# A change to a kernel

A Trainium2 kernel in raw Bass. Each change is traced through the code before it is run; then its result is given, and at the end why.

## The inputs

From the reference program:

~~~python
kernel_name = 'mk_decoder_preln_d1_seqx_r8_6e700e'
~~~

The reference program's inputs, by name, type and shape:

~~~text
x: float32 [2, 512, 128]
ctx_768: float32 [2, 77, 96]
L0_attn_W_qkv: float32 [384, 128]
L0_attn_W_o: float32 [128, 128]
L0_xattn_Wq: float32 [128, 128]
L0_xattn_bq: float32 [128]
L0_xattn_Wk: float32 [96, 128]
L0_xattn_bk: float32 [128]
L0_xattn_Wv: float32 [96, 128]
L0_xattn_bv: float32 [128]
L0_xattn_W1: float32 [128, 256]
L0_xattn_b1: float32 [256]
L0_xattn_W2: float32 [256, 128]
L0_xattn_b2: float32 [128]
L0_ffn_gate_w: float32 [128, 8]
L0_ffn_w1: float32 [8, 128, 512]
L0_ffn_w2: float32 [8, 512, 128]
~~~

## The kernel

This version passes the check below. Parts that the changes do not touch are left out, as marked.

~~~python
from contextlib import ExitStack
import numpy as np
import concourse.bass as bass
from concourse import mybir
F32 = mybir.dt.float32
BF16 = mybir.dt.bfloat16
F32R = mybir.dt.float32r
ALU = mybir.AluOpType
ACT = mybir.ActivationFunctionType
AX = mybir.AxisListType
P = 128
B, S, C, H = 2, 512, 128, 16
HD = C // H
NT = S // P
M, CT = 77, 96
MP = 80
E, CAP, FF = 8, 2 * S // 8, 512
NC = FF // P
G = 4
NG = H // G
SCALE = float(np.float32(HD ** -0.5))
EPS = 1e-5
PARTS = 3
SLOT_ROWS = PARTS * PARTS * HD
ALIBI = SLOT_ROWS
MAXROW = 96
ROWS = MAXROW + 2
VW = 32
def max_units(kind):
    if kind == "cross":
        return [(t, tuple(range(G)), M) for t in range(NT)]
    return ([(3, (h,), 4 * P) for h in range(G)] + [(2, (h,), 3 * P) for h in range(G)]
            + [(1, (0, 1), 2 * P), (1, (2, 3), 2 * P), (0, (0, 1, 2, 3), P)])
def exp_units(kind):
    if kind == "cross":
        return [(S * h, S, [(h, 0, 0, 0)]) for h in range(G)]
    units = []
    for a in (0, 2):
        for h in (a, a + 1):
            units.append((2 * S * h, S, [(h, 0, 0, 0)]))
            units.append((2 * S * h + S, S, [(h, 1, 0, 1), (h, 3, 3 * P, 3)]))
        units.append((2 * S * G + S * (a // 2), S, [(a, 2, 0, 2), (a + 1, 2, 2 * P, 2)]))
    return units
WEIGHT = {"score_slot": 0.85, "cross_slot": 0.85, "max": 0.6, "negmax": 1.0, "values": 0.9, "values_out": 0.6,
# ... lines 45 to 48 left out
VALUE_SLOTS = (2, 3, 5, 6, 7, 8, 9)
NEGROW_DELAY = 3
LEAD_UNITS = 6
def together(streams, requires, bank_users):
    clocks, places, order, done = [0.0] * len(streams), [0] * len(streams), [], {}
    holder = None
    while True:
        choice = None
        for i, stream in enumerate(streams):
            if places[i] == len(stream):
                continue
            entry = stream[places[i]][1]
            needs = requires.get(entry, [])
            if any(need not in done for need in needs):
                continue
            if holder and holder[0] != i and entry and entry[0] in bank_users["all"]:
                continue
            at = max([clocks[i]] + [done[need] for need in needs])
            if choice is None or at < choice[0]:
                choice = (at, i)
        if choice is None:
            break
        at, i = choice
        weight, entry = streams[i][places[i]]
        places[i] += 1
        clocks[i] = at + weight
        if entry:
            order.append(entry)
            done[entry] = clocks[i]
            if holder and holder[0] == i and entry[0] == holder[1]:
                holder = None
            if entry[0] in bank_users["held"]:
                holder = (i, bank_users["held"][entry[0]])
    assert all(p == len(stream) for p, stream in zip(places, streams))
    return order
def schedule():
    def weigh(*entries):
        return [(WEIGHT[entry[0]], entry) for entry in entries]
    def maxima(n):
        return weigh(*[("max", n, i) for i in range(len(max_units(KIND(n))))])
    def finish(n):
        return weigh(*[("values", n, j) for j in range(NT if KIND(n) == "self" else 1)], ("values_out", n)) \
            + [(WEIGHT["pause"], None)] + weigh(("output", n))
    def step(n, ahead=(), lead=0):
        entries = []
        add = entries.append
        slot = WEIGHT["score_slot" if KIND(n) == "self" else "cross_slot"]
        exp = [("scores", n, i) for i in range(len(exp_units(KIND(n))))]
        mx = [("max", m, i) for m in ahead for i in range(len(max_units(KIND(m))))][lead:]
        n_slots = max(len(exp), len(mx))
        chunks = [entry for _, entry in finish(n - 1)] if n not in FIRST else []
        for i in range(n_slots):
            if i < len(exp):
                add((slot, exp[i]))
            for _ in range(-(-len(mx) // (n_slots - i))):
                add((0 if i < len(exp) else slot, mx.pop(0)))
                m, last = entries[-1][1][1:]
                if last == len(max_units(KIND(m))) - 1:
                    add((0, ("negmax", m)))
                    pending.append([m, NEGROW_DELAY if KIND(n) == "self" else 1])
            if pending:
                pending[0][1] -= 1
                if pending[0][1] < 0:
                    add((0, ("negrow", pending.pop(0)[0])))
            if chunks and (i in VALUE_SLOTS if n_slots > 6 else i >= 1):
                add((0, chunks.pop(0)))
        entries.extend((slot / 2, c) for c in chunks)
        return entries
    def tail(b):
        return weigh(("onT", b), ("residual", b), ("sum", b), ("norm", b), ("xnT", 1, b), ("q2", b), ("q2parts", b),
                     ("q2read", b))
    def mlp(b):
        return weigh(("onT", B + b), ("hidden", b, 0), ("hidden", b, 1), ("mlp", b), ("sum", B + b),
                     ("norm", B + b), ("xnT", 2, b), ("gate", b), ("probs", b), ("choice", b))
    def selection(b):
        return weigh(*[("top", b, r) for r in range(ROUNDS)], ("slots", b), ("slotsT", b))
    def experts(b):
        first, last = b * E, (b + 1) * E
        entries = [("choose", first), ("gather", first), ("turn", first), ("choose", first + 1)]
        for k in range(first, last):
            entries.append(("experts_hidden", k))
            if k + 1 < last:
                entries.append(("gather", k + 1))
            if k + 2 < last:
                entries.append(("choose", k + 2))
            entries.append(("experts_out", k))
            if k > first:
                entries.append(("combine", k - 1))
            if k + 1 < last:
                entries.append(("turn", k + 1))
        entries += [("combine", last - 1), ("combined", b)]
        return [(WEIGHT["expert"], entry) for entry in entries]
    def beginning(n):
        return maxima(n) + weigh(("negmax", n)) + [(0, ("negrow", n))]
    pending = []
    attention = maxima(0) + weigh(("negmax", 0)) + maxima(1)[0:LEAD_UNITS]
    attention.insert(3 - LEAD_UNITS, (0, ("negrow", 0)))
    attention += step(0, [1, 2], LEAD_UNITS) + weigh(("context_keys",))
    for n in range(1, 2 * NG - 2):
        attention += step(n, [n + 2])
    attention += step(6) + step(7, [8, 9]) + step(8, [10]) + step(9, [11]) + step(10) + step(11) + finish(11)
    attention += beginning(12) + beginning(13) + step(12, [14]) + step(13, [15]) + step(14) + step(15) + finish(15)
    chains = [tail(b) + mlp(b) + selection(b) + weigh(("finish", b)) for b in range(B)]
    requires = {("onT", 0): [("output", 3)], ("onT", 1): [("output", 7)], ("max", 8, 0): [("q2read", 0)],
                ("max", 12, 0): [("q2read", 1)], ("onT", 2): [("output", 11), ("q2parts", 1)],
                ("onT", 3): [("output", 15), ("choice", 0)], ("weights", 0): [("output", 7)],
                ("choose", 0): [("slotsT", 0)], ("choose", E): [("slotsT", 1)],
                ("finish", 0): [("combined", 0)], ("finish", 1): [("combined", 1)],
                ("experts_hidden", 0): [("weights", 3)]}
    bank_users = {"held": {"residual": "sum", "mlp": "sum", "q2": "q2parts"},
                  "all": ("onT", "residual", "xnT", "q2", "hidden", "mlp", "gate", "choice", "slotsT", "finish")}
    return together([attention + experts(0) + experts(1)] + chains + [weigh(*[("weights", i) for i in range(4)])],
                    requires, bank_users)
GROUPS = [("self", b, g) for b in range(B) for g in range(NG)] + [("cross", b, g) for b in range(B) for g in range(NG)]
NGR = len(GROUPS)
ROUNDS = CAP // 8
FIRST = (0, 12)
def KIND(n):
    return GROUPS[n][0]
MX_FIRST, ST_FIRST = [0], [0]
for _kind, _, _ in GROUPS:
    MX_FIRST.append(MX_FIRST[-1] + len(max_units(_kind)))
    ST_FIRST.append(ST_FIRST[-1] + len(exp_units(_kind)))
def play(handlers):
    for what, *args in schedule():
        if what in handlers:
            handlers[what](*args)
def split(engine, link, parts, value, rest):
    link(engine.tensor_copy(parts[:, 0], value))
    link(engine.tensor_tensor(rest, value, parts[:, 0], ALU.subtract))
    link(engine.tensor_copy(parts[:, 1], rest))
    return engine.tensor_tensor(parts[:, 2], rest, parts[:, 1], ALU.subtract)
def decoder_block(nc, x, first, ctxw, late, rows, k_fixed, q_fixed, k2_fixed, mw1, mw2, out):
    MXB, STB = 3, 2
    ctx = ExitStack()
    with ctx:
        def sb(name, shape, dt=F32):
            return ctx.enter_context(nc.sbuf_tensor(name, shape, dt))
        def sem(name):
            return ctx.enter_context(nc.semaphore(name))
        def cut(tile, *widths):
            at, res = 0, []
            for w in widths:
                res.append(tile[:, at:at + w])
                at += w
            return res
        ps = [ctx.enter_context(nc.psum_tensor(f"bank{i}", [P, 512], F32)) for i in range(8)]
        mx_banks = [ps[2], ps[3], ps[7]]
        st_banks = [ps[4], ps[5]]
        pv_bank, tp_bank, tail_bank = ps[0], ps[1], ps[6]
        gather_banks, hid_banks, turn_bank, y_bank, comb_bank = [ps[2], ps[3]], [ps[5], ps[1]], ps[4], ps[7], ps[0]
        x_sb = sb("x_sb", [P, B, NT, C])
        xn = sb("xn", [P, B, NT, C])
        xnT = sb("xnT", [P, B, S])
        stats = sb("stats", [P, NT, 6])
        mv = sb("mv", [P, B * NT, 2])
# ... lines 205 to 225 left out
        V2s = sb("V2s", [M, B, H, VW])
        prob = [sb(f"prob{i}", [P, 5 * 2 * S]) for i in range(2)]
        nmax = [sb(f"nmax{i}", [P, NT, G]) for i in range(2)]
        nmp = [sb(f"nmp{i}", [P, NT, 2, G], BF16) for i in range(2)]
# ... lines 230 to 232 left out
        on = [sb(f"on{b}", [P, NT, C]) for b in range(B)]
        onT = [sb(f"onT{b}", [P, S]) for b in range(B)]
        mw1_sb = Ks[0][:].rearrange("p h s -> p (h s)").bitcast(F32).rearrange("p (e f) -> p e f", e=E)
        mw2_sb = Ks[1][:].rearrange("p h s -> p (h s)").bitcast(F32).rearrange("p (e c n) -> p e c n", e=E, c=NC)
        q32 = [Qs[b][:].rearrange("p h s -> p (h s)").bitcast(F32) for b in range(B)]
        h1 = [q32[b][:, 0:2 * S].rearrange("p (j s) -> p j s", j=2) for b in range(B)]
        work, sel, slot = ([q32[b][0:E, i * S:(i + 1) * S] for b in range(B)] for i in (2, 3, 4))
        ones = sb("ones", [E, S])
        top8 = sb("top8", [E, 8])
        gmax = sb("gmax", [P, NT])
        gsum = sb("gsum", [P, NT])
        pr = [sb(f"pr{b}", [P, NT, E]) for b in range(B)]
        pr_rest = sb("pr_rest", [P, NT, E])
        prs = [sb(f"prs{b}", [P, PARTS, NT, E], BF16) for b in range(B)]
        xns = [sb(f"xns{b}", [P, PARTS, NT, C], BF16) for b in range(B)]
        onehot = [sb(f"onehot{i}", [P, NT, CAP], BF16) for i in range(2)]
        scatter = [sb(f"scatter{i}", [P, S], F32R) for i in range(2)]
        ys = [sb(f"ys{i}", [P, 2, C], F32R) for i in range(2)]
        slT = [sb(f"slT{b}", [P, NT, E]) for b in range(B)]
        pslot = [sb(f"pslot{i}", [P, 1]) for i in range(2)]
        combT = [oT[b] for b in range(B)]
        hidden = [prob[0][:, i * S:(i + 1) * S] for i in range(2)]
        xin = [prob[1][:, i * CAP:(i + 1) * CAP] for i in range(2)]
        q_scr = [nc.dram_tensor(f"q_scr{i}", (PARTS, HD * H, S), BF16, kind="Internal").ap() for i in range(2 * B)]
        k_scr = [nc.dram_tensor(f"k_scr{b}", (PARTS, HD * H, S), BF16, kind="Internal").ap() for b in range(B)]
        k2_scr = nc.dram_tensor("k2_scr", (PARTS, HD * H, B * MP), BF16, kind="Internal").ap()
        s_x = [sem(f"s_x{b}") for b in range(B)]
        s_first = sem("s_first")
        s_ctxw = sem("s_ctxw")
        s_late = sem("s_late")
        s_moew = sem("s_moew")
        s_const = sem("s_const")
        s_fixed = [sem(f"s_fixed{b}") for b in range(B)]
        s_fixed2 = sem("s_fixed2")
        s_vpad = sem("s_vpad")
        s_dve = sem("s_dve")
        s_pool = sem("s_pool")
        s_identb = sem("s_identb")
        s_var = sem("s_var")
        s_rstd = sem("s_rstd")
        s_xn = sem("s_xn")
        s_centred = sem("s_centred")
# ... lines 275 to 321 left out
        s_slT = sem("s_slT")
        s_onehot = sem("s_onehot")
        s_gather = sem("s_gather")
        s_xin = sem("s_xin")
        s_pslot = sem("s_pslot")
        s_turn = sem("s_turn")
        s_scatter = sem("s_scatter")
        s_hid = sem("s_hid")
        s_gelu = sem("s_gelu")
        s_yp = sem("s_yp")
        s_yhi = sem("s_yhi")
        s_y = sem("s_y")
# ... lines 334 to 341 left out
        def _(sp):
            ROWS_OF_PART = PARTS * HD
            HALF = H // 2
            def write_q(i):
                sp.wait_ge(s_qparts, i + 1)
                sp.dma_start(q_scr[i].rearrange("p c s -> c p s"), qparts[i % 2][:]).then_inc(s_qscr, 16)
            def read_q(i, b):
                sp.wait_ge(s_qscr, 16 * (i + 1))
                if i >= B:
                    sp.wait_ge(s_st, ST_FIRST[NG * (b + 1)])
                for half in range(2):
                    for p in range(PARTS):
                        src = q_scr[i][p].rearrange("(d h) s -> d h s", d=HD)[:, HALF * half:HALF * (half + 1)]
                        src = src.rearrange("d h s -> d (h s)").unsqueeze(0).to_broadcast([PARTS, HD, HALF * S])
                        dst = Qs[b][ROWS_OF_PART * p:ROWS_OF_PART * (p + 1), HALF * half:HALF * (half + 1)]
                        sp.dma_start(dst.rearrange("p h s -> p (h s)"), src).then_inc(s_qstack[i][half], 16)
            def write_k(i, scr, width):
                sp.wait_ge(s_kparts[i], 1)
                sp.dma_start(scr.rearrange("p c s -> c p s"), kparts[i % 2][:, :, 0:width]).then_inc(s_kscr, 16)
            def read_k(i, tile, scr):
                sp.wait_ge(s_kscr, 16 * (i + 1))
                src = scr.rearrange("p (d h) s -> (p d) h s", d=HD)
                for half in range(2):
                    heads = slice(HALF * half, HALF * (half + 1))
                    for r in range(PARTS):
                        sp.dma_start(tile[ROWS_OF_PART * r:ROWS_OF_PART * (r + 1), heads], src[:, heads])\
                            .then_inc(s_kstack[i][half], 16)
# ... lines 369 to 386 left out
            read_k(1, Ks[1], k_scr[1])
            def negmax(n):
                kind, b, g = GROUPS[n]
                sp.wait_ge(s_nmT, n + 1)
                sp.dma_start(Qs[b][MAXROW:ROWS, G * g:G * g + G], nmT[n % 2][:]).then_inc(s_nmrow[n % 2], 16)
            def context_keys():
                sp.dma_start(K2s[SLOT_ROWS:ROWS], k2_fixed).then_inc(s_fixed2, 16)
                write_k(2, k2_scr, B * MP)
                read_k(2, K2s, k2_scr)
            def weights(i):
                if i == 0:
                    sp.wait_ge(s_st, ST_FIRST[B * NG])
                tile, src = ((mw1_sb, mw1), (mw2_sb, mw2))[i // 2]
                half = slice(i % 2 * (E // 2), (i % 2 + 1) * (E // 2))
                sp.dma_start(tile[:, half], src[:, half]).then_inc(s_moew, 16)
            def finish(b):
                sp.wait_ge(s_fin, b + 1)
                sp.dma_start(out.rearrange("b (t p) c -> p b t c", p=P)[:, b], x_sb[:, b]).then_inc(s_out, 16)
# ... lines 405 to 409 left out
        def _(pool):
            links = 0
            def link(ins):
                nonlocal links
                links += 1
                ins.then_inc(s_pool, 1)
                pool.wait_ge(s_pool, links)
            def rstd_of(n, b):
                pool.wait_ge(s_var, n + 1)
                pool.tensor_tensor(rstd[:, NT * b:NT * b + NT], veps[:, NT * b:NT * b + NT], neghalf[:],
                                   ALU.pow).then_inc(s_rstd, 1)
            link(pool.memset(neghalf[:], -0.5))
            pool.memset(V2s[:], 0.0).then_inc(s_vpad, 1)
            pool.memset(Vs[0][:], 0.0).then_inc(s_vpad, 1)
            rstd_of(0, 0)
            link(pool.memset(maskb[:], 0.0))
            pool.affine_select(out=maskb[:], in_=maskb[:], compare_op=ALU.is_ge, fill=-1e30, base=0,
                               pattern=[[-1, P]], channel_multiplier=1).then_inc(s_const, 1)
            pool.wait_ge(s_vpad, 2)
            pool.memset(V2s[:, :, :, HD:HD + 1], 1.0).then_inc(s_vpad, 1)
            pool.memset(Vs[0][:, :, :, HD:HD + 1], 1.0).then_inc(s_vpad, 1)
            rstd_of(1, 1)
            pool.memset(Vs[1][:], 0.0).then_inc(s_vpad, 1)
            pool.wait_ge(s_vpad, 5)
            pool.memset(Vs[1][:, :, :, HD:HD + 1], 1.0).then_inc(s_vpad, 1)
            for i, width in ((1, S), (2, B * MP)):
                pool.wait_ge(s_kfull, i + 1)
                if i == 2:
                    pool.wait_ge(s_kscr, 16)
                split(pool, link, kparts[i % 2][:, :, 0:width], full[2][:, 0:width], rest[2][:, 0:width])\
                    .then_inc(s_kparts[i], 1)
                pool.wait_ge(s_kparts[i], 1)
            link(pool.memset(ones[:], 1.0))
            def scores(n, i):
                if KIND(n) == "cross":
                    return
                at, width, blocks = exp_units("self")[i]
                pool.wait_ge(s_exp, ST_FIRST[n] + i + 1)
                nb = len(blocks)
                if nb == 1:
                    v = prob[n % 2][:, at:at + P].unsqueeze(1)
                else:
                    step = blocks[1][2]
                    v = prob[n % 2][:, at:at + S].rearrange("p (n s) -> p n s", s=P)[:, 0:step // P + 1:step // P, :]
                pool.affine_select(out=v, in_=v, compare_op=ALU.is_ge, fill=0.0, base=0,
                                   pattern=[[0, nb], [1, P]], channel_multiplier=-1).then_inc(s_causal, 1)
            def reciprocal_deviation(i):
                b = i % B
                rstd_of(B + i, b)
                if i < B:
                    if i == 0:
                        pool.wait_ge(s_late, 32)
                    pool.wait_ge(s_centred, i + 1)
                    pool.tensor_tensor(x_sb[:, b], x_sb[:, b], b2_sb.unsqueeze(1).to_broadcast([P, NT, C]), ALU.add)\
                        .then_inc(s_b2, 1)
            def split_tokens(ln, b):
                if ln == 2:
                    pool.wait_ge(s_norm, B + b + 1)
                    split(pool, link, xns[b], xn[:, b], rest[2][:].rearrange("p (t c) -> p t c", t=NT))\
                        .then_inc(s_xns, 1)
            def split_probs(b):
                pool.wait_ge(s_pr, b + 1)
                split(pool, link, prs[b], pr[b][:], pr_rest[:]).then_inc(s_prs, 1)
            play({"scores": scores, "xnT": split_tokens, "choice": split_probs,
                  "norm": reciprocal_deviation})
        @block.scalar
        def _(act):
            def copy_xnT(i, b, bank):
                act.wait_ge(s_xnTp, i + 1)
                act.copy(xnT[:, b], bank[:]).then_inc(s_xnT, 1)
            def copy_values(b):
                act.wait_ge(s_vp, b + 1)
                act.wait_ge(s_vpad, 4 + 2 * b)
                act.copy(Vs[b][:, :, :, 0:HD], v_banks[b][:].rearrange("p (t h d) -> p t h d", t=NT, d=HD))\
                    .then_inc(s_v, 1)
            def scale_queries(b):
                act.wait_ge(s_qp, b + 1)
                act.activation(full[3 * b][:], q_banks[b][:], ACT.Copy, scale=SCALE).then_inc(s_qfull, 1)
            def copy_keys(i, width):
                act.wait_ge(s_kp, i + 1)
                if i == 2:
                    act.wait_ge(s_kparts[1], 1)
                if i < B:
                    act.copy(full[1 + i][:, 0:width], k_banks[i][:, 0:width]).then_inc(s_kfull, 1)
                else:
                    act.activation(full[2][:, 0:width], k_banks[i][:, 0:width], ACT.Identity, bias=bk_sb[:, 0:1])\
                        .then_inc(s_kfull, 1)
# ... lines 497 to 502 left out
            for b in range(B):
                act.copy(V2s[:, b, :, 0:HD], v_banks[2][0:M, b * C:(b + 1) * C].rearrange("p (h d) -> p h d", d=HD))\
                    .then_inc(s_v, 1)
            act.wait_ge(s_late, 32)
            copy_keys(2, B * MP)
            def negmax_out(n):
                act.wait_ge(s_nmTp, n + 1)
                if n >= 2:
                    act.wait_ge(s_nmrow[n % 2], 16 * (n // 2))
                act.copy(nmT[n % 2][:], tp_bank[:].bitcast(BF16)[0:2 * G, 0:S]).then_inc(s_nmT, 1)
            def scores(n, i):
                rows = P if KIND(n) == "self" else M
                at, width, blocks = exp_units(KIND(n))[i]
                seq = ST_FIRST[n] + i
                act.wait_ge(s_st, seq + 1)
                if n >= 2:
                    act.wait_ge(s_pv, n - 1)
                act.activation(prob[n % 2][0:rows, at:at + width], st_banks[seq % STB][0:rows, 0:width],
                               ACT.Exp).then_inc(s_exp, 1)
            def values_out(n):
                act.wait_ge(s_pv, n + 1)
                if n >= 2:
                    act.wait_ge(s_oTp, n - 1)
                act.copy(oT[n % 2][:], pv_bank[:]).then_inc(s_oT, 1)
            def scale_tokens(i):
                b = i % B
                act.wait_ge(s_centred, i + 1)
                act.wait_ge(s_rstd, B + i + 1)
                for t in range(NT):
                    ins = act.activation(xn[:, b, t], xn[:, b, t], ACT.Copy, scale=rstd[:, NT * b + t:NT * b + t + 1])
                ins.then_inc(s_norm, 1)
            def hidden_mlp(b, j):
                act.wait_ge(s_h1p, 2 * b + j + 1)
                act.activation(h1[b][:, j], tail_bank[:], ACT.Relu, bias=b1_sb[:, j:j + 1]).then_inc(s_h1, 1)
            def gate(b):
                act.wait_ge(s_gz, b + 1)
                act.activation(pr[b][:], pr[b][:], ACT.Exp).then_inc(s_gexp, 1)
            def turn(k):
                act.wait_ge(s_turn, k + 1)
                if k >= 2:
                    act.wait_ge(s_comb, k - 1)
                act.copy(scatter[k % 2][:], turn_bank[:].bitcast(BF16)[:, 0:S]).then_inc(s_scatter, 1)
            def experts_hidden(k):
                act.wait_ge(s_hid, k + 1)
                if k >= 2:
                    act.wait_ge(s_yp, k - 1)
                act.activation(hidden[k % 2], hid_banks[k % 2][:], ACT.Gelu).then_inc(s_gelu, 1)
            def experts_out(k):
                act.wait_ge(s_yp, k + 1)
                act.wait_ge(s_pslot, k + 1)
                if k >= 2:
                    act.wait_ge(s_comb, k - 1)
                act.activation(ys[k % 2][:, 0], y_bank[:, 0:C], ACT.Copy, scale=pslot[k % 2][:, 0:1])\
                    .then_inc(s_yhi, 1)
            def gathered(b):
                act.wait_ge(s_comb, E * (b + 1))
                act.copy(combT[b][:], comb_bank[:]).then_inc(s_combT, 1)
            play({"negrow": negmax_out, "norm": scale_tokens, "combined": gathered, "scores": scores, "values_out": values_out,
                  "xnT": lambda ln, b: copy_xnT(B * ln + b, b, tail_bank), "hidden": hidden_mlp, "gate": gate,
                  "turn": turn, "experts_hidden": experts_hidden, "experts_out": experts_out})
        @block.vector
        def _(dve):
            links = 0
            def link(ins):
                nonlocal links
                links += 1
                ins.then_inc(s_dve, 1)
                dve.wait_ge(s_dve, links)
            def statistics(b):
                for t in range(NT):
                    ins = dve.bn_stats(stats[:, t], x_sb[:, b, t])
                link(ins)
                for t in range(NT):
                    ins = dve.bn_aggr(mv[:, NT * b + t], stats[:, t])
                link(ins)
                dve.tensor_scalar(veps[:, NT * b:NT * b + NT], mv[:, NT * b:NT * b + NT, 1], EPS, None, ALU.add)\
                    .then_inc(s_var, 1)
            def normalise_tokens(n, b):
                dve.wait_ge(s_rstd, n + 1)
                for t in range(NT):
                    i = NT * b + t
                    ins = dve.tensor_scalar(xn[:, b, t], x_sb[:, b, t], mv[:, i, 0:1], rstd[:, i:i + 1],
                                            ALU.subtract, ALU.mult)
                ins.then_inc(s_xn, 1)
                dve.wait_ge(s_xn, n + 1)
            def split_queries(i, value):
                if i >= B:
                    dve.wait_ge(s_qscr, 16 * (i - 1))
                split(dve, link, qparts[i % 2], value, rest[0][:]).then_inc(s_qparts, 1)
            def cross_queries(b):
                dve.wait_ge(s_qp, B + b + 1)
                dve.tensor_scalar(full[0][:], tail_bank[:], bq_sb[:, 0:1], SCALE, ALU.add, ALU.mult)\
                    .then_inc(s_q2full, 1)
                dve.wait_ge(s_q2full, b + 1)
                split_queries(B + b, full[0][:])
# ... lines 598 to 615 left out
            def maxima(n, i):
                t, heads, keys = max_units(KIND(n))[i]
                seq = MX_FIRST[n] + i
                dve.wait_ge(s_mx, seq + 1)
                bank = mx_banks[seq % MXB][:, 0:len(heads) * keys].rearrange("p (h k) -> p h k", k=keys)
                dve.tensor_reduce(nmax[n % 2][:, t, heads[0]:heads[0] + len(heads)], bank, AX.X, ALU.max,
                                  negate=True).then_inc(s_mxfree, 1)
            def negmax(n):
                dve.wait_ge(s_mxfree, MX_FIRST[n + 1])
                if n >= 2:
                    dve.wait_ge(s_nmTp, n - 1)
                link(dve.tensor_copy(nmp[n % 2][:, :, 0, :], nmax[n % 2][:]))
                dve.tensor_tensor(nmp[n % 2][:, :, 1, :], nmax[n % 2][:], nmp[n % 2][:, :, 0, :], ALU.subtract)\
                    .then_inc(s_nmp, 1)
            def output(n):
                kind, b, g = GROUPS[n]
                dve.wait_ge(s_oTp, n + 1)
                tp = tp_bank[:].rearrange("p (t h w) -> p t h w", t=NT, w=VW)
                link(dve.reciprocal(rden[:], tp[:, :, :, HD]))
                w = G * HD
                o = on[b][:, :, w * g:w * g + w].rearrange("p t (h d) -> p t h d", d=HD)
                dve.tensor_tensor(o, tp[:, :, :, 0:HD], rden[:].unsqueeze(3).to_broadcast([P, NT, G, HD]),
                                  ALU.mult).then_inc(s_on, 1)
                dve.wait_ge(s_on, n + 1)
            def copy_onT(i):
                dve.wait_ge(s_onTp, i + 1)
                dve.tensor_copy(onT[i % B][:], tail_bank[:]).then_inc(s_onT, 1)
            def add_residual(i, b):
                dve.wait_ge(s_resp, i + 1)
                if i >= B:
                    dve.wait_ge(s_b2, i - B + 1)
                xb = x_sb[:, b].rearrange("p t c -> p (t c)")
                dve.tensor_tensor(xb, tail_bank[:], xb, ALU.add).then_inc(s_res, 1)
                dve.wait_ge(s_res, i + 1)
                statistics(b)
                for t in range(NT):
                    ins = dve.tensor_scalar(xn[:, b, t], x_sb[:, b, t], mv[:, NT * b + t, 0:1], None, ALU.subtract)
                ins.then_inc(s_centred, 1)
            def gate(b):
                dve.wait_ge(s_gate, b + 1)
                z = tail_bank[:, 0:NT * E].rearrange("p (n e) -> p n e", e=E)
                link(dve.tensor_reduce(gmax[:], z, AX.X, ALU.max))
                dve.tensor_tensor(pr[b][:], z, gmax[:].unsqueeze(2).to_broadcast([P, NT, E]), ALU.subtract)\
                    .then_inc(s_gz, 1)
            def probs(b):
                dve.wait_ge(s_gexp, b + 1)
                link(dve.tensor_reduce(gsum[:], pr[b][:], AX.X, ALU.add))
                link(dve.reciprocal(gsum[:], gsum[:]))
                dve.tensor_tensor(pr[b][:], pr[b][:], gsum[:].unsqueeze(2).to_broadcast([P, NT, E]), ALU.mult)\
                    .then_inc(s_pr, 1)
                dve.wait_ge(s_pr, b + 1)
            def choice(b):
                dve.wait_ge(s_prT, b + 1)
                dve.tensor_copy(work[b], tail_bank[0:E, :]).then_inc(s_work, 1)
                dve.wait_ge(s_work, b + 1)
            def top(b, r):
                link(dve.max(top8[:], work[b]))
                link(dve.match_replace(work[b], top8[:], work[b], -1.0))
            def slots(b):
                link(dve.tensor_scalar(sel[b], work[b], 0.0, None, ALU.is_lt))
                link(dve.tensor_tensor_scan(slot[b], sel[b], ones[:], 0.0, ALU.add, ALU.mult))
                dve.tensor_tensor(slot[b], slot[b], sel[b], ALU.mult).then_inc(s_slot, 1)
            def slotsT(b):
                dve.wait_ge(s_slotT, b + 1)
                dve.tensor_copy(slT[b][:], tail_bank[:, 0:NT * E].rearrange("p (t n) -> p t n", t=NT)).then_inc(s_slT, 1)
                dve.wait_ge(s_slT, b + 1)
            def choose(k):
                b, e = divmod(k, E)
                if k >= 2:
                    dve.wait_ge(s_turn, k - 1)
                dve.tensor_tensor(onehot[k % 2][:], iota_sb.unsqueeze(1).to_broadcast([P, NT, CAP]),
                                  slT[b][:, :, e:e + 1].to_broadcast([P, NT, CAP]), ALU.is_equal)\
                    .then_inc(s_onehot, 1)
            def gather(k):
                dve.wait_ge(s_gather, k + 1)
                if k >= 2:
                    dve.wait_ge(s_hid, k - 1)
                bank = gather_banks[k % 2]
                dve.tensor_copy(xin[k % 2], bank[:, 0:CAP]).then_inc(s_xin, 1)
                if k >= 2:
                    dve.wait_ge(s_y, k - 1)
                dve.tensor_reduce(pslot[k % 2][:], bank[:, CAP:CAP + PARTS], AX.X, ALU.add).then_inc(s_pslot, 1)
            def experts_out(k):
                dve.wait_ge(s_yhi, k + 1)
                dve.wait_ge(s_pslot, k + 1)
                dve.scalar_tensor_tensor(ys[k % 2][:, 1], y_bank[:, 0:C], pslot[k % 2][:, 0:1], ys[k % 2][:, 0],
                                         ALU.mult, ALU.subtract).then_inc(s_y, 1)
            def finish(b):
                dve.wait_ge(s_combTp, b + 1)
                xb = x_sb[:, b].rearrange("p t c -> p (t c)")
                dve.tensor_tensor(xb, tail_bank[:], xb, ALU.add).then_inc(s_fin, 1)
            play({"max": maxima, "negmax": negmax, "output": output, "onT": copy_onT,
                  "sum": lambda i: add_residual(i, i % B),
                  "q2parts": cross_queries,
                  "gate": gate, "probs": probs,
                  "choice": choice, "top": top, "slots": slots, "slotsT": slotsT, "choose": choose,
                  "gather": gather, "experts_out": experts_out, "finish": finish})
        @block.tensor
        def _(pe):
            def transposed(bank, tiles):
                for t in range(NT):
                    src = tiles(t)
                    ins = pe.transpose(bank[0:src.shape[1], t * P:t * P + P], src, ident_sb)
                return ins
            pe.wait_ge(s_first, 16)
            for b in range(B):
                pe.wait_ge(s_xn, b + 1)
                transposed(ps[2 + b], lambda t: xn[:, b, t]).then_inc(s_xnTp, 1)
                pe.wait_ge(s_xnT, b + 1)
                pe.matmul(k_banks[b][:], wqkvT_sb[:, C:2 * C], xnT[:, b], start=True, stop=True).then_inc(s_kp, 1)
                pe.matmul(q_banks[b][:], wqkvT_sb[:, 0:C], xnT[:, b], start=True, stop=True).then_inc(s_qp, 1)
                for t in range(NT):
                    ins = pe.matmul(v_banks[b][:, t * C:(t + 1) * C], xnT[:, b, t * P:(t + 1) * P],
                                    wqkvT_sb[:, 2 * C:3 * C], start=True, stop=True)
                ins.then_inc(s_vp, 1)
# ... lines 731 to 744 left out
            def operands(n):
                kind, b, g = GROUPS[n]
                if kind == "self":
                    return Qs[b][0:ROWS, G * g:G * g + G], Ks[b][0:ROWS, G * g:G * g + G]
                return Qs[b][0:ROWS, G * g:G * g + G], K2s[0:ROWS, G * g:G * g + G, MP * b:MP * b + M]
            def max_scores(n, i):
                kind, b, g = GROUPS[n]
# ... lines 752 to 763 left out
                if seq >= MXB:
                    pe.wait_ge(s_mxfree, seq - MXB + 1)
                bank = mx_banks[seq % MXB]
                for j, h in enumerate(heads):
                    ins = pe.matmul(bank[:, j * keys:(j + 1) * keys], q[0:MAXROW, h, t * P:(t + 1) * P],
# ... lines 769 to 773 left out
                ins.then_inc(s_mx, 1)
            def negmax(n):
                pe.wait_ge(s_nmp, n + 1)
                take("outputs", (s_nmT, n + 1))
                for t in range(NT):
                    ins = pe.transpose(tp_bank[:].bitcast(BF16)[0:2 * G, t * P:(t + 1) * P],
                                       nmp[n % 2][:, t].rearrange("p i h -> p (i h)"), identb[:])
                ins.then_inc(s_nmTp, 1)
            def scores(n, i):
                kind, b, g = GROUPS[n]
                q, k = operands(n)
# ... lines 785 to 815 left out
            users = {}
            def take(bank, user):
                if bank in users:
                    pe.wait_ge(*users[bank])
                users[bank] = user
            def output(n):
                pe.wait_ge(s_oT, n + 1)
                take("outputs", (s_on, n + 1))
                transposed(tp_bank, lambda t: oT[n % 2][:, t * P:(t + 1) * P]).then_inc(s_oTp, 1)
            def turn_on(i):
                pe.wait_ge(s_on, NG * (i + 1))
                take("tail", (s_onT, i + 1))
                transposed(tail_bank, lambda t: on[i % B][:, t]).then_inc(s_onTp, 1)
            def residual(b):
                pe.wait_ge(s_late, 32)
                pe.wait_ge(s_onT, b + 1)
                take("tail", (s_res, b + 1))
                for t in range(NT):
                    ins = pe.matmul(tail_bank[:, t * C:(t + 1) * C], onT[b][:, t * P:(t + 1) * P], woT_sb, start=True,
                                    stop=True)
                ins.then_inc(s_resp, 1)
            def turn_xn(ln, b):
                i = B * ln + b
                pe.wait_ge(s_norm, i - B + 1)
                take("tail", (s_xnT, i + 1))
                transposed(tail_bank, lambda t: xn[:, b, t]).then_inc(s_xnTp, 1)
            def q2(b):
                pe.wait_ge(s_xnT, B + b + 1)
                take("tail", (s_q2full, b + 1))
                pe.matmul(tail_bank[:], wq_sb, xnT[:, b], start=True, stop=True).then_inc(s_qp, 1)
            def hidden_mlp(b, j):
                pe.wait_ge(s_onT, B + b + 1)
                take("tail", (s_h1, 2 * b + j + 1))
                pe.matmul(tail_bank[:], w1_sb[:, j * C:(j + 1) * C], onT[b][:], start=True, stop=True).then_inc(s_h1p, 1)
            def mlp(b):
                pe.wait_ge(s_h1, 2 * b + 2)
                take("tail", (s_res, B + b + 1))
                for t in range(NT):
                    for j in range(2):
                        ins = pe.matmul(tail_bank[:, t * C:(t + 1) * C], h1[b][:, j, t * P:(t + 1) * P],
                                        w2_sb[:, j * C:(j + 1) * C], start=(j == 0), stop=(j == 1),
                                        skip_group_check=True)
                ins.then_inc(s_resp, 1)
            def gate(b):
                pe.wait_ge(s_xnT, 2 * B + b + 1)
                take("tail", (s_gz, b + 1))
                for t in range(NT):
                    ins = pe.matmul(tail_bank[:, t * E:(t + 1) * E], xnT[:, b, t * P:(t + 1) * P], gw_sb, start=True,
                                    stop=True)
                ins.then_inc(s_gate, 1)
            def choice(b):
                pe.wait_ge(s_pr, b + 1)
                take("tail", (s_work, b + 1))
                transposed(tail_bank, lambda t: pr[b][:, t]).then_inc(s_prT, 1)
            def slots(b):
                pe.wait_ge(s_slot, b + 1)
                take("tail", (s_slT, b + 1))
                for t in range(NT):
                    ins = pe.transpose(tail_bank[:, t * E:(t + 1) * E], slot[b][:, t * P:(t + 1) * P],
                                       ident_sb[0:E, 0:E])
                ins.then_inc(s_slotT, 1)
            def gather(k):
                b, e = divmod(k, E)
                pe.wait_ge(s_onehot, k + 1)
                pe.wait_ge(s_xns, b + 1)
                pe.wait_ge(s_prs, b + 1)
                if k >= 2:
                    pe.wait_ge(s_pslot, k - 1)
                bank = gather_banks[k % 2]
                for t in range(NT):
                    for i in range(PARTS):
                        pe.matmul(bank[:, 0:CAP], xns[b][:, i, t], onehot[k % 2][:, t], start=(t == 0 and i == 0),
                                  stop=(t == NT - 1 and i == PARTS - 1), skip_group_check=True)
                for t in range(NT):
                    ins = pe.matmul(bank[:, CAP:CAP + PARTS], onehot[k % 2][:, t], prs[b][:, :, t, e],
                                    start=(t == 0), stop=(t == NT - 1), skip_group_check=True)
                ins.then_inc(s_gather, 1)
            def turn(k):
                if k >= 1:
                    pe.wait_ge(s_scatter, k)
                for t in range(NT):
                    ins = pe.transpose(turn_bank[:].bitcast(BF16)[:, t * P:(t + 1) * P], onehot[k % 2][:, t],
                                       identb[:])
                ins.then_inc(s_turn, 1)
            def experts_hidden(k):
                b, e = divmod(k, E)
                if k == 0:
                    pe.wait_ge(s_moew, 64)
                pe.wait_ge(s_xin, k + 1)
                if k >= 2:
                    pe.wait_ge(s_gelu, k - 1)
                for c in range(NC):
                    ins = pe.matmul(hid_banks[k % 2][:, c * CAP:(c + 1) * CAP], mw1_sb[:, e, c * P:(c + 1) * P],
                                    xin[k % 2], start=(c == 0), stop=True, skip_group_check=True)
                ins.then_inc(s_hid, 1)
            def experts_out(k):
                b, e = divmod(k, E)
                pe.wait_ge(s_gelu, k + 1)
                if k >= 1:
                    pe.wait_ge(s_y, k)
                for c in range(NC):
                    ins = pe.matmul(y_bank[:, 0:C], hidden[k % 2][:, c * CAP:(c + 1) * CAP], mw2_sb[:, e, c],
                                    start=(c == 0), stop=(c == NC - 1))
                ins.then_inc(s_yp, 1)
            def combine(k):
                b, e = divmod(k, E)
                pe.wait_ge(s_y, k + 1)
                pe.wait_ge(s_scatter, k + 1)
                if e == 0 and b:
                    pe.wait_ge(s_combT, b)
                for i in range(2):
                    ins = pe.matmul(comb_bank[:], ys[k % 2][:, i], scatter[k % 2][:], start=(e == 0 and i == 0),
                                    stop=(e == E - 1 and i == 1))
                ins.then_inc(s_comb, 1)
            def finish(b):
                pe.wait_ge(s_combT, b + 1)
                take("tail", (s_fin, b + 1))
                transposed(tail_bank, lambda t: combT[b][:, t * P:(t + 1) * P]).then_inc(s_combTp, 1)
            play({"finish": finish, "max": max_scores, "negrow": negmax, "scores": scores, "values": values, "output": output,
                  "onT": turn_on, "residual": residual, "xnT": turn_xn, "q2": q2, "hidden": hidden_mlp, "mlp": mlp,
                  "gate": gate, "choice": choice, "slotsT": slots, "gather": gather, "turn": turn, "experts_hidden": experts_hidden,
                  "experts_out": experts_out, "combine": combine})
def bf16_parts(v):
    out = []
    for _ in range(PARTS):
        hi = (v.view(np.uint32) & np.uint32(0xFFFF0000)).view(np.float32)
        out.append((hi.view(np.uint32) >> 16).astype(np.uint16))
        v = (v - hi).astype(np.float32)
    return np.stack(out)
def fixed_rows(rows, width):
    out = np.zeros((ROWS - SLOT_ROWS, H, width), np.uint16)
    for row, bits in rows:
        out[row - SLOT_ROWS] = bits
    return out
def shape_constants():
    slopes = np.float32([(2.0 ** -0.5) ** (i + 1) for i in range(H)])
    alibi = bf16_parts(np.ascontiguousarray(-(slopes[:, None] * np.arange(S, dtype=np.float32)[None, :])))
    one = np.uint16(0x3F80)
    return {
        "k_fixed": fixed_rows([(ALIBI + i, alibi[i]) for i in range(PARTS)] + [(MAXROW, one), (MAXROW + 1, one)], S),
        "q_fixed": fixed_rows([(ALIBI + i, one) for i in range(PARTS)], S),
        "k2_fixed": fixed_rows([(MAXROW, one), (MAXROW + 1, one)], B * MP),
    }
def kernel(x, ctx_768, L0_attn_W_qkv, L0_attn_W_o, L0_xattn_Wq, L0_xattn_bq, L0_xattn_Wk, L0_xattn_bk,
# ... lines 960 to 964 left out
    def channel_first(w):
        return w.reshape(w.shape[0], H, HD).transpose(0, 2, 1).reshape(w.shape[0], C)
    wqkvT = a(L0_attn_W_qkv).T
    padded = np.zeros((CT, B, MP), np.float32)
# ... lines 969 to 987 left out
    for name, v in data.items():
        v = np.ascontiguousarray(v)
        arrays[f"in_{name}"] = v
        t = nc.dram_tensor(f"in_{name}", v.shape, mybir.dt.from_np(v.dtype), kind="ExternalInput").ap()
        args[name] = t.bitcast(BF16) if v.dtype == np.uint16 else t
    out = nc.dram_tensor("out", (B, S, C), F32, kind="ExternalOutput").ap()
# ... lines 994 to 997 left out
~~~

## The check

Each version is built for the chip and then run in the instruction-level simulator with its race detector on. The run must end, and the outputs must be finite and agree with the reference within bounds. A version can fail by a data race, a semaphore race, a deadlock, NaN or inf, wrong values, a read of memory that it has not written, or a refusal by the build. The simulator fills memory that was never written with NaN and refuses most reads of bytes that still belong to an earlier tile.

## Change 1, to the kernel above

~~~diff
--- before.py
+++ after.py
@@ -146,23 +146,28 @@
     attention += step(0, [1, 2], LEAD_UNITS) + weigh(("context_keys",))
     for n in range(1, 2 * NG - 2):
         attention += step(n, [n + 2])
-    attention += step(6) + step(7, [8, 9]) + step(8, [10]) + step(9, [11]) + step(10) + step(11) + finish(11)
-    attention += beginning(12) + beginning(13) + step(12, [14]) + step(13, [15]) + step(14) + step(15) + finish(15)
+    attention += step(6) + step(7) + finish(7)
+    for n in (8, 12):
+        attention += step(n, [n + 2]) + step(n + 1, [n + 3]) + step(n + 2) + step(n + 3) + finish(n + 3)
     chains = [tail(b) + mlp(b) + selection(b) + weigh(("finish", b)) for b in range(B)]
-    requires = {("onT", 0): [("output", 3)], ("onT", 1): [("output", 7)], ("max", 8, 0): [("q2read", 0)],
-                ("max", 12, 0): [("q2read", 1)], ("onT", 2): [("output", 11), ("q2parts", 1)],
+    requires = {("onT", 0): [("output", 3)], ("onT", 1): [("output", 7)], ("max", 8, 0): [("q2read", 0), ("negmax", 7)],
+                ("max", 12, 0): [("q2read", 1), ("negmax", 11)], ("onT", 2): [("output", 11), ("q2parts", 1)],
                 ("onT", 3): [("output", 15), ("choice", 0)], ("weights", 0): [("output", 7)],
                 ("choose", 0): [("slotsT", 0)], ("choose", E): [("slotsT", 1)],
                 ("finish", 0): [("combined", 0)], ("finish", 1): [("combined", 1)],
                 ("experts_hidden", 0): [("weights", 3)]}
+    for n in (8, 12):
+        requires[("scores", n, 0)] = [("negrow", n), ("negmax", n + 1)]
+        requires[("scores", n + 1, 0)] = [("negrow", n + 1)]
     bank_users = {"held": {"residual": "sum", "mlp": "sum", "q2": "q2parts"},
                   "all": ("onT", "residual", "xnT", "q2", "hidden", "mlp", "gate", "choice", "slotsT", "finish")}
-    return together([attention + experts(0) + experts(1)] + chains + [weigh(*[("weights", i) for i in range(4)])],
+    return together([attention + experts(0) + experts(1)] + chains + [weigh(*[("weights", i) for i in range(4)])]
+                    + [beginning(n) + beginning(n + 1) for n in (8, 12)],
                     requires, bank_users)
 GROUPS = [("self", b, g) for b in range(B) for g in range(NG)] + [("cross", b, g) for b in range(B) for g in range(NG)]
 NGR = len(GROUPS)
 ROUNDS = CAP // 8
-FIRST = (0, 12)
+FIRST = (0, 8, 12)
 def KIND(n):
     return GROUPS[n][0]
 MX_FIRST, ST_FIRST = [0], [0]
@@ -253,6 +258,7 @@
         combT = [oT[b] for b in range(B)]
         hidden = [prob[0][:, i * S:(i + 1) * S] for i in range(2)]
         xin = [prob[1][:, i * CAP:(i + 1) * CAP] for i in range(2)]
+        yf = [prob[1][:, 2 * CAP + i * C:2 * CAP + (i + 1) * C] for i in range(2)]
         q_scr = [nc.dram_tensor(f"q_scr{i}", (PARTS, HD * H, S), BF16, kind="Internal").ap() for i in range(2 * B)]
         k_scr = [nc.dram_tensor(f"k_scr{b}", (PARTS, HD * H, S), BF16, kind="Internal").ap() for b in range(B)]
         k2_scr = nc.dram_tensor("k2_scr", (PARTS, HD * H, B * MP), BF16, kind="Internal").ap()
@@ -470,7 +476,10 @@
             def split_probs(b):
                 pool.wait_ge(s_pr, b + 1)
                 split(pool, link, prs[b], pr[b][:], pr_rest[:]).then_inc(s_prs, 1)
-            play({"scores": scores, "xnT": split_tokens, "choice": split_probs,
+            def experts_out(k):
+                pool.wait_ge(s_yhi, k + 1)
+                pool.tensor_tensor(ys[k % 2][:, 1], yf[k % 2], ys[k % 2][:, 0], ALU.subtract).then_inc(s_y, 1)
+            play({"experts_out": experts_out, "scores": scores, "xnT": split_tokens, "choice": split_probs,
                   "norm": reciprocal_deviation})
         @block.scalar
         def _(act):
@@ -537,6 +546,11 @@
             def gate(b):
                 act.wait_ge(s_gz, b + 1)
                 act.activation(pr[b][:], pr[b][:], ACT.Exp).then_inc(s_gexp, 1)
+            def gather(k):
+                act.wait_ge(s_gather, k + 1)
+                if k >= 2:
+                    act.wait_ge(s_hid, k - 1)
+                act.copy(xin[k % 2], gather_banks[k % 2][:, 0:CAP]).then_inc(s_xin, 1)
             def turn(k):
                 act.wait_ge(s_turn, k + 1)
                 if k >= 2:
@@ -552,6 +566,7 @@
                 act.wait_ge(s_pslot, k + 1)
                 if k >= 2:
                     act.wait_ge(s_comb, k - 1)
+                act.activation(yf[k % 2], y_bank[:, 0:C], ACT.Copy, scale=pslot[k % 2][:, 0:1])
                 act.activation(ys[k % 2][:, 0], y_bank[:, 0:C], ACT.Copy, scale=pslot[k % 2][:, 0:1])\
                     .then_inc(s_yhi, 1)
             def gathered(b):
@@ -559,7 +574,7 @@
                 act.copy(combT[b][:], comb_bank[:]).then_inc(s_combT, 1)
             play({"negrow": negmax_out, "norm": scale_tokens, "combined": gathered, "scores": scores, "values_out": values_out,
                   "xnT": lambda ln, b: copy_xnT(B * ln + b, b, tail_bank), "hidden": hidden_mlp, "gate": gate,
-                  "turn": turn, "experts_hidden": experts_hidden, "experts_out": experts_out})
+                  "gather": gather, "turn": turn, "experts_hidden": experts_hidden, "experts_out": experts_out})
         @block.vector
         def _(dve):
             links = 0
@@ -681,6 +696,8 @@
                 dve.wait_ge(s_slT, b + 1)
             def choose(k):
                 b, e = divmod(k, E)
+                if e == 0:
+                    dve.wait_ge(s_slT, b + 1)
                 if k >= 2:
                     dve.wait_ge(s_turn, k - 1)
                 dve.tensor_tensor(onehot[k % 2][:], iota_sb.unsqueeze(1).to_broadcast([P, NT, CAP]),
@@ -688,18 +705,10 @@
                     .then_inc(s_onehot, 1)
             def gather(k):
                 dve.wait_ge(s_gather, k + 1)
-                if k >= 2:
-                    dve.wait_ge(s_hid, k - 1)
                 bank = gather_banks[k % 2]
-                dve.tensor_copy(xin[k % 2], bank[:, 0:CAP]).then_inc(s_xin, 1)
                 if k >= 2:
                     dve.wait_ge(s_y, k - 1)
                 dve.tensor_reduce(pslot[k % 2][:], bank[:, CAP:CAP + PARTS], AX.X, ALU.add).then_inc(s_pslot, 1)
-            def experts_out(k):
-                dve.wait_ge(s_yhi, k + 1)
-                dve.wait_ge(s_pslot, k + 1)
-                dve.scalar_tensor_tensor(ys[k % 2][:, 1], y_bank[:, 0:C], pslot[k % 2][:, 0:1], ys[k % 2][:, 0],
-                                         ALU.mult, ALU.subtract).then_inc(s_y, 1)
             def finish(b):
                 dve.wait_ge(s_combTp, b + 1)
                 xb = x_sb[:, b].rearrange("p t c -> p (t c)")
@@ -708,8 +717,7 @@
                   "sum": lambda i: add_residual(i, i % B),
                   "q2parts": cross_queries,
                   "gate": gate, "probs": probs,
-                  "choice": choice, "top": top, "slots": slots, "slotsT": slotsT, "choose": choose,
-                  "gather": gather, "experts_out": experts_out, "finish": finish})
+                  "choice": choice, "top": top, "slots": slots, "slotsT": slotsT, "choose": choose, "gather": gather, "finish": finish})
         @block.tensor
         def _(pe):
             def transposed(bank, tiles):
@@ -881,6 +889,7 @@
                 pe.wait_ge(s_prs, b + 1)
                 if k >= 2:
                     pe.wait_ge(s_pslot, k - 1)
+                    pe.wait_ge(s_xin, k - 1)
                 bank = gather_banks[k % 2]
                 for t in range(NT):
                     for i in range(PARTS):
@@ -912,7 +921,7 @@
                 b, e = divmod(k, E)
                 pe.wait_ge(s_gelu, k + 1)
                 if k >= 1:
-                    pe.wait_ge(s_y, k)
+                    pe.wait_ge(s_yhi, k)
                 for c in range(NC):
                     ins = pe.matmul(y_bank[:, 0:C], hidden[k % 2][:, c * CAP:(c + 1) * CAP], mw2_sb[:, e, c],
                                     start=(c == 0), stop=(c == NC - 1))
~~~

### Trace

1. Hunks in order.
- Schedule: groups 8, 9 and 12, 13 get their `beginning` entries as two extra streams. `requires` gains `negmax` and `negrow` edges, and `FIRST` becomes `(0, 8, 12)`.
- `yf`: two F32 views in `prob[1]`, columns 256:384 and 384:512.
- Pool: new `experts_out`, which reads `yf` and `ys[..., 0]`, writes `ys[..., 1]` and increments `s_y`.
- Act: new `gather` copies `gather_banks[k % 2][:, 0:CAP]` to `xin` and increments `s_xin`. `experts_out` gains a first activation into `yf`.
- Vector: `choose` gains a wait on `s_slT`. `gather` loses the copy and its `s_hid` wait. `experts_out` is removed with its `s_yhi` and `s_pslot` waits.
- PE: `gather` also waits `s_xin >= k - 1`. `experts_out` waits `s_yhi >= k` in place of `s_y`.

2. Is the order of maxima still ascending, as `seq = MX_FIRST[n] + i` needs? Group 7's maxima run in `step(5, [7])`. `("max", 8, 0)` requires `("negmax", 7)`, so it follows them. `max 10` sits in `step(8, [10])` behind `("scores", 8, 0)`, which requires `("negmax", 9)`. `max 12` requires `("negmax", 11)`, and `max 14` follows `scores 12, 0`, which requires `negmax 13`. The three banks rotate as before.

3. Could `negrow 8` be played before `negrow 7`? Step 5 has 11 slots and its last maximum falls at i=10, so the pending delay drops from 3 to 2. Step 6 takes it to 1, 0 and -1, so `negrow 7` follows `scores 6, 2`, about 3 × 0.85 = 2.55 after `negmax 7`. The extra stream needs 4 × 0.6 + 1.0 = 3.4 first, so 7 precedes 8. For 11 against 12, `negmax 11` ends step 9 and `negrow 11` follows `scores 10, 0`, 0.85 later, again under 3.4. The counts of `s_nmT` and `s_nmTp` stay in order.

4. Is any value group lost or doubled? `finish(6)` rides in step 7 and `finish(7)` is explicit. Step 8 adds none because 8 is in `FIRST`, and steps 9 to 11 carry 8 to 10. `finish(11)` is explicit, and the second trip does the same to 15. `scores(9)` waits `s_pv >= 8`, which `finish(7)` supplies earlier. All engines play one list, and the printed waits of the moved entries point backwards in it or to another engine's part of the same entry. Parts of `max_scores`, `scores` and `values` are left out and are not guessed at.

5. Are the bytes of `yf` free? `xin` takes columns 0:256 of `prob[1]`, and `yf` takes 256:512 of 5120. Act writes `yf` at k=0 after `s_yp >= 1`, and PE issued group 15's values before that. The Trainium skill's TensorE page states that matmuls start and complete in program order, so the reads of `prob[1]` are over.

6. Does Pool read a finished `yf`? Only the second activation carries `.then_inc(s_yhi, 1)`. The skill calls ScalarE's queue strict FIFO, which is an issue rule. `scale_tokens` likewise increments only on its last of four activations, but that is no proof by itself. The two writes go to different buffers, and a one-engine stream finishing its earlier, equal-sized operation later is not indicated. This remains a small doubt.

7. Reuse of `yf` and `ys`: at k=2 Act waits `s_comb >= 1`. `combine(0)` waited `s_y >= 1`, which is Pool's subtraction of trip 0. At k=15 the wait is `s_comb >= 14`, combine 13, the same slot. Pool's operands are all SBUF, as the ban on GpSimd touching PSUM requires. Each element stays on its own partition, and no previous Pool result is read.

8. `pslot`: at k=2 vector waits `s_y >= 1`. That follows `s_yhi >= 1`, after both scaled activations of trip 0, so overwriting slot 0 is ordered. `y_bank`: PE at k=1 waits `s_yhi >= 1`. Act is now its only reader and both its reads precede that increment, so dropping `s_y` is sound there.

9. `xin`: Act at k=2 waits `s_hid >= 1`, so `experts_hidden(0)` has read slot 0. PE waits `s_xin >= k + 1` before reading. `hid_banks[1]` is `ps[1]`, the former `tp_bank`, last read by vector in `output(15)`. The old `s_xin` came from vector and covered this. Now `s_onehot`, issued by vector after `output(15)`, covers it through PE's `gather`.

10. Gather bank reuse: PE at k=2 waits both `s_pslot >= 1` and `s_xin >= 1`, so both readers of `ps[2]` are done before the next write.

11. What orders the two readers against each other? At k=0 Act waits only `s_gather >= 1` and runs `act.copy(xin[k % 2], gather_banks[k % 2][:, 0:CAP])`. Vector waits the same `s_gather >= 1` and runs `dve.tensor_reduce(pslot[k % 2][:], bank[:, CAP:CAP + PARTS], ...)`. Both operands lie in `ps[2]`: columns 0:128 and 128:131, all 128 partitions, so the same four quadrants. Before the change vector did both, one after the other.

12. Is there an indirect order? `s_xin` is waited on only by PE, in `gather` and `experts_hidden`, and the reduction at k=0 follows neither of these waits. Act waits `s_pslot` only in `experts_out`, later in its queue. At k=1 the same holds in `ps[3]`. At k=2 vector also waits `s_y >= 1` and Act `s_hid >= 1`; neither names the other's trip 2 read. The pair is unordered on every trip, and at k=0 both are released by one increment.

13. Do two reads count? The skill's PSUM page says two engines on one bank and quadrant collide even for a ScalarE read beside a VectorE read, at disjoint columns, with an error and mostly wrong data. No byte is written by either, so a detector that looks only for a writer would stay silent. That is the uncertain link.

14. `choose` waits `s_slT >= b + 1`, a count vector reached in `slotsT`, which `requires` places earlier. No cycle arises from it. Semaphores keep one producer each: `s_xin` Act, `s_y` Pool, `s_pslot` vector.

15. Weighing: the schedule, the slot reuse and the moved waits close. The one fault that stands on every schedule is Act's copy and vector's reduction in one gather bank with nothing between them, first at k=0. The forecast is a PSUM bank conflict, tempered by the doubt whether read against read is reported.

Verdict before the run: it fails with a data race (chance of passing: 45 in 100).

### Result

The version failed with a data race.

~~~text
PsumBankConflict: PSUM bank conflict (core 0): Activation READ(bank2) and the earlier DVE READ(bank2) both use PSUM bank 2, partitions 0-31, and nothing orders them: the earlier instruction is DVE instruction #345 and engine Activation is only synchronized with DVE instructions through #344.
Prior Instruction I-1821 : DVE TensorReduce wait:S[s_gather]>=1 out=[dt.float32@pslot0_set:[[1, 128], [1, 1]]] in=[dt.float32@bank2_set+128:[[512, 128], [1, 3]]] op=AluOpType.add axis=AxisListType.X  update:S[s_pslot]++1
Current Instruction I-929 : ACT TensorCopy wait:S[s_gather]>=1 out=[dt.float32@prob1_set:[[5120, 128], [1, 128]]] in=[dt.float32@bank2_set:[[512, 128], [1, 128]]]  update:S[s_xin]++1
~~~

## Trying a fix

Steps 11 to 13 found it: bank2 is `ps[2]`, I-929 is Act's copy at k=0 and I-1821 vector's `tensor_reduce`, both released by `s_gather>=1`. The repair here orders the two reads; vector waiting on `s_xin` lets the copy, which `experts_hidden` needs first, go first.

~~~diff
--- before.py
+++ after.py
@@ -706,4 +706,5 @@
             def gather(k):
                 dve.wait_ge(s_gather, k + 1)
+                dve.wait_ge(s_xin, k + 1)
                 bank = gather_banks[k % 2]
                 if k >= 2:
~~~

With `s_xin >= k + 1` the reduction follows Act's copy on every trip, and PE's next write still waits for both. No cycle is seen: Act's `gather(k)` needs only `s_gather` and, from k=2, `s_hid >= k - 1`, both supplied by earlier entries. `y_bank` has Act as its only reader. The remaining risk is a later fault that the first hid, such as Pool's subtraction on F32R operands or the unsignalled write of `yf`. A pass is likely. Chance of passing: 87 in 100.

The patched version passed the check.

The run confirms that `dve.wait_ge(s_xin, k + 1)` satisfies the check and that the check finds no later fault; the patched version was not run on a chip. It cures the fault: the reduction follows the copy's completion on each trip. It gives up the overlap of the two reads in one bank and puts the reduction behind Act's `s_hid` wait from k=2. The engine split stays. One detail given before the run is wrong: `s_gather >= k + 1` is supplied by PE's part of the same `gather` entry, not by an earlier entry. That part waits only for counts from earlier entries, so there is still no cycle.

## Why change 1 failed

The deciding rule is in the message and on the Trainium skill's PSUM page: two engines may not access one bank and quadrant at once, reads against reads and disjoint columns included. In the starting kernel both reads stood on vector's own queue, so no second engine read the gather result from the bank. By that page two such reads that overlap on a chip raise a collision error (status 1004) and mostly return wrong data, a smaller share of it for smaller reads; near the edge of the overlap the data can be wrong without the error. This kernel was not run on a chip.

The trace in hindsight. The forecast was right. Steps 11 and 12 decided it. One part of step 3 is false: `negmax 11` does not end step 9, because `finish(8)` has four chunks and only three slots take one, so `("output", 8)` follows at weight 0.85 / 2 = 0.425. `negrow 11` therefore comes 0.425 + 0.85 = 1.275 after `negmax 11`, not 0.85. That is still under 3.4, so the order that step 3 concludes stands.

The result settles step 13's doubt: the checker does report read against read. Step 6's small doubt about the unmarked `yf` activation was not named by the message. The patched version keeps that activation, so the check accepts it; that says nothing of a chip.

To carry over. When two engines access one PSUM bank in the same 32-partition quadrant, check that something orders one access after the other's completion, even if both only read and their columns are disjoint.
